# A change to a kernel

A Trainium2 kernel in Tile for eight cores. Each change is traced through the code before it is run; then its result is given, and at the end why.

## The inputs

From the reference program:

~~~python
kernel_name = 'mk_xattn_ffn_d2_seqx_r4_99bfd0'
~~~

The reference program's inputs, by name, type and shape, before any split over the cores:

~~~text
x: bfloat16 [8, 256, 256]
ctx_1024: bfloat16 [8, 256, 256]
L0_xattn_in_proj_w: bfloat16 [768, 256]
L0_xattn_in_proj_b: bfloat16 [768]
L0_xattn_out_w: bfloat16 [256, 256]
L0_xattn_out_b: bfloat16 [256]
L0_ffn_router_w: bfloat16 [16, 256]
L0_ffn_gate_up_w: bfloat16 [16, 256, 512]
L0_ffn_down_w: bfloat16 [16, 256, 256]
L0_ffn_shared_gate_w: bfloat16 [512, 256]
L0_ffn_shared_up_w: bfloat16 [512, 256]
L0_ffn_shared_down_w: bfloat16 [256, 512]
L1_xattn_Wq: bfloat16 [256, 256]
L1_xattn_bq: bfloat16 [256]
L1_xattn_Wk: bfloat16 [256, 256]
L1_xattn_bk: bfloat16 [256]
L1_xattn_Wv: bfloat16 [256, 256]
L1_xattn_bv: bfloat16 [256]
L1_xattn_Wo: bfloat16 [256, 256]
L1_xattn_bo: bfloat16 [256]
L1_ffn_W_router: bfloat16 [256, 8]
L1_ffn_b_router: bfloat16 [8]
L1_ffn_W1: bfloat16 [8, 256, 1024]
L1_ffn_b1: bfloat16 [8, 1024]
L1_ffn_W2: bfloat16 [8, 1024, 256]
L1_ffn_b2: bfloat16 [8, 256]
~~~

## The kernel

This version passes the check below. Parts that the changes do not touch are left out, as marked.

~~~python
import ml_dtypes
import numpy as np
import concourse.bass as bass
from concourse import mybir
BF = mybir.dt.bfloat16
F32 = mybir.dt.float32
F16 = mybir.dt.float16
I32 = mybir.dt.int32
A = mybir.AluOpType
ACT = mybir.ActivationFunctionType
AX = mybir.AxisListType
PS = bass.MemoryType.PSUM
ZLO, ZHI = 2.0**-60, 2.0**60
C0 = 64
# ... lines 15 to 17 left out
def fast_path(tc, nc, ins, wp, ap, tp, psM, cst, msk, zz, flg, acc1, cst_d, msk_d, io_d):
    PE, V, S, G = nc.tensor, nc.vector, nc.scalar, nc.gpsimd
    ident, tri, ones = cst[:, 0:128], cst[:, 128:256], cst[:, 256:384]
    def load(name, shape, src, eng=None, dt=BF, t=None):
        t = t if t is not None else wp.tile(shape, dt, name=name)
        (eng or nc.sync).dma_start(out=t[:], in_=src)
        return t
    def rows(n):
        return ins[n][:, :].rearrange("(b p) d -> p b d", p=128)
    warm = ap.tile([128, 1], F32, name="warm")
    neghalf = ap.tile([128, 1], F32, name="neghalf")
    hot = ap.tile([128, 512], BF, name="hot", tag="Pe00")
    V.memset(neghalf[:], -0.5)
    V.memset(hot[:], 0.0)
    tok = "o (b p) d -> p (o b) d"
    xb16 = load("xb16", [128, 2, 256], ins["x"][:, :, :].rearrange(tok, p=128))
    cx16 = load("cx16", [128, 2, 256], ins["ctx_1024"][:, :, :].rearrange(tok, p=128), S)
    load("cst", None, cst_d[:, :], S, t=cst)
    S.activation(out=warm[:], in_=neghalf[:], func=ACT.Exp)
    ipw = load("ipw", [128, 6, 256], rows("L0_xattn_in_proj_w"))
    br0 = load("br0", [6, 128], ins["L0_xattn_in_proj_b"][:].rearrange("(b p) -> b p", p=128))
    load("msk", None, msk_d[:, :], t=msk)
    ow0 = load("ow0", [128, 2, 256], rows("L0_xattn_out_w"))
    ob0 = load("ob0", [128, 256], ins["L0_xattn_out_b"][:].partition_broadcast(128))
    rw0 = load("rw0", [16, 256], ins["L0_ffn_router_w"][:, :])
    sg = load("sg", [128, 4, 256], rows("L0_ffn_shared_gate_w"))
    su = load("su", [128, 4, 256], rows("L0_ffn_shared_up_w"))
# ... lines 45 to 54 stand in the diff
        gu.append(load(f"gu{q}", [128, 4, 2, 512], ins["L0_ffn_gate_up_w"][4 * q : 4 * q + 4].rearrange("e (k p) f -> p e k f", p=128)))
    for q in range(4):
        dw.append(load(f"dw{q}", [128, 4, 2, 256], ins["L0_ffn_down_w"][4 * q : 4 * q + 4].rearrange("e (k p) f -> p e k f", p=128)))
    rw1 = load("rw1", [128, 2, 8], rows("L1_ffn_W_router"))
    rb1 = load("rb1", [1, 8], ins["L1_ffn_b_router"][:].unsqueeze(0))
    b2r = load("b2r", [8, 256], ins["L1_ffn_b2"][:, :])
    w1, w2 = [], []
    for e in range(8):
        wc = wp.tile([128, 4096], BF, name=f"wc{e}", tag=f"gu{e - 4}" if e > 4 else f"wc{e}")
        w1.append(wc[:, 0:2048].rearrange("p (k f) -> p k f", k=2))
        w2.append(wc[:, 2048:4096].rearrange("p (k f) -> p k f", k=8))
        nc.sync.dma_start(out=w1[e], in_=ins["L1_ffn_W1"][e].rearrange("(k p) f -> p k f", p=128))
        nc.sync.dma_start(out=w2[e], in_=ins["L1_ffn_W2"][e].rearrange("(k p) f -> p k f", p=128))
    def cp(eng, o, i):
        if eng is S:
            S.copy(out=o, in_=i)
        else:
            eng.tensor_copy(out=o, in_=i)
    def psum(shape, dt=F32):
        return psM.tile(shape, dt, name="mm", tag="mm")
    def tok_tile(nm, dt=BF, tag=None):
        return ap.tile([128, 2, 256], dt, name=nm, tag=tag or nm)
    def tgroup(dst, blocks, eng):
        pt = psum([128, len(blocks) * 128], BF)
        for i, b in enumerate(blocks):
            PE.transpose(pt[:, i * 128 : (i + 1) * 128], b, ident)
        cp(eng, dst, pt[:])
    def sqT(nm, w, eng):
        t = tok_tile(nm)
        tgroup(t[:], [w[:, b, k * 128 : (k + 1) * 128] for k in range(2) for b in range(2)], eng)
        return t
    def ln_a(xin, tb, nm):
        st = ap.tile([128, 6], F32, name=f"st{nm}{tb}")
# ... lines 88 to 95 stand in the diff
    def trans_tok(xn, xT, tb, eng):
        pt = psum([128, 2, 128], BF)
        for k in range(2):
            PE.transpose(pt[:, k, :], xn[:, tb, k * 128 : (k + 1) * 128], ident)
        cp(eng, xT[:, :, tb * 128 : (tb + 1) * 128], pt[:])
    def cols(t, base=0):
        return lambda k, ob: t[:, k, base + ob * 128 : base + ob * 128 + 128]
    def bias_k(bcols, nm):
        bm = ap.tile([128, 2, 2], F32, name="bm" + nm)
        G.tensor_tensor(out=bm[:], in0=msk[:, 0:2].unsqueeze(2).to_broadcast([128, 2, 2]), in1=bcols.unsqueeze(1).to_broadcast([128, 2, 2]), op=A.mult)
        return bm
    def k_mm(wk):
        pks = []
        for ob in range(2):
            pk = psum([128, 256])
            for k in range(2):
                PE.matmul(pk[:], lhsT=wk(k, ob), rhs=cT[:, k, :], start=(k == 0), stop=(k == 1))
            pks.append(pk)
        return pks
    def k_ev(pk, kk, ob, bm, bcols, eng):
        for p in range(2):
            if eng is S:
                S.activation(out=kk[p][:, ob, :], in_=pk[:], func=ACT.Identity, scale=msk[:, p : p + 1], bias=bm[:, p, ob : ob + 1])
            else:
                V.tensor_scalar(out=kk[p][:, ob, :], in0=pk[:], scalar1=bcols[:, ob : ob + 1], scalar2=msk[:, p : p + 1], op0=A.add, op1=A.mult)
    def v_proj(wv, vv, eng):
        pv = psum([128, 2, 256])
        for tb in range(2):
# ... lines 124 to 130 left out
    def out_const(woT, bcols, obc, nm):
        bvb = ap.tile([128, 2, 128], BF, name="bvb" + nm)
        G.tensor_copy(out=bvb[:], in_=bcols.unsqueeze(2).to_broadcast([128, 2, 128]))
        pc = psum([128, 256])
        for k in range(2):
            PE.matmul(pc[:], lhsT=bvb[:, k, :], rhs=woT[:, k, :], start=(k == 0), stop=(k == 1))
        cb = ap.tile([128, 256], F32, name="cb" + nm)
        V.tensor_tensor(out=cb[:], in0=pc[:], in1=obc[:], op=A.add)
        return cb
    def attn_out(po, on, tb, zi):
        rz = zz[:, zi * 16 : zi * 16 + 16]
        V.reciprocal(out=rz, in_=po[:, :, 16])
        V.tensor_tensor(out=on[:, tb, :].rearrange("p (h d) -> p h d", d=16), in0=po[:, :, 0:16], in1=rz.unsqueeze(2).to_broadcast([128, 16, 16]), op=A.mult)
    def proj(oT, woT, xres, xo, tb):
        py = psum([128, 256])
        for k in range(2):
            PE.matmul(py[:], lhsT=oT[:, k, tb * 128 : (tb + 1) * 128], rhs=woT[:, k, :], start=(k == 0), stop=(k == 1))
        V.tensor_tensor(out=xo[:, tb, :], in0=py[:], in1=xres[:, tb, :], op=A.add)
    ph = psum([128, 512])
    for i in range(7):
        PE.matmul(ph[:], lhsT=hot[:, 0:128], rhs=hot[:], start=True, stop=True)
    vv0, vv1 = v_tile("0"), v_tile("1")
    cT, xn0, xT0 = tok_tile("cT"), tok_tile("xn0"), tok_tile("xT0")
    mvs = [ln_a(xb16, tb, "0") for tb in range(2)]
    ln_b(xb16, xn0, 0, mvs[0])
    for tb in range(2):
        trans_tok(cx16, cT, tb, S)
# ... lines 158 to 165 stand in the diff
    bT0 = ap.tile([128, 6], F32, name="bT0")
    cp(V, bT0[:], pb[:])
    bm0 = bias_k(bT0[:, 2:4], "0")
    for tb in range(2):
        trans_tok(xn0, xT0, tb, (V, S)[tb])
    kk0 = [tok_tile(f"kk0{p}") for p in range(2)]
    pk = k_mm(cols(ipT, 256))
    k_ev(pk[0], kk0, 0, bm0, bT0[:, 2:4], V)
    k_ev(pk[1], kk0, 1, bm0, bT0[:, 2:4], S)
    Q0 = tok_tile("Q0")
    pq = []
    for ob in range(2):
        t = psum([128, 256])
        for k in range(2):
            PE.matmul(t[:], lhsT=cols(ipT)(k, ob), rhs=xT0[:, k, :], start=(k == 0), stop=(k == 1))
        pq.append(t)
    S.activation(out=Q0[:, 0, :], in_=pq[0][:], func=ACT.Identity, bias=bT0[:, 0:1])
    V.tensor_scalar(out=Q0[:, 1, :], in0=pq[1][:], scalar1=bT0[:, 1:2], scalar2=None, op0=A.add)
    def s_mm(sp, t, kk, Q, ob, p, c, ks, qs):
# ... lines 185 to 187 left out
    def half(w):
        return slice(w * 128, w * 128 + 128)
    on0, oT0, xn1, xT1 = tok_tile("on0"), tok_tile("oT0"), tok_tile("xn1"), tok_tile("xT1")
    x1, xr0 = tok_tile("x1", F32), tok_tile("xr0", F32)
    with tc.tile_pool(name="psS", bufs=2, space=PS) as psS:
        def s_tiles():
            return [psS.tile([128, 2, 512], F32, name="S", tag="S") for _ in range(2)]
        def exp(sp):
            e = tp.tile([128, 2, 512], BF, name="P")
            S.activation(out=e[:], in_=sp[:], func=ACT.Exp)
            return e
        def S0(sp, w, ts):
            for ob in range(2):
                for p in range(2):
                    for t in ts:
                        s_mm(sp, t, kk0, Q0, ob, p, (ob * 2 + p) * 128, half(w), half(w))
        def PV0(po, e, w, t):
            for j in (2 * t, 2 * t + 1):
                for ob in range(2):
                    for p in range(2):
                        c = (ob * 2 + p) * 128
                        h = ob * 8 + j * 2 + p
                        PE.matmul(po[:, h, :], lhsT=e[:, j % 2, c : c + 128], rhs=vv0[:, w, h, :], start=True, stop=True)
        spa = s_tiles()
        S0(spa, 0, (0, 1))
        ea = [exp(spa[0]), exp(spa[1])]
        for k in range(2):
            ipT_group(k, 4, 6, V)
# ... lines 216 to 257 stand in the diff
        def route_top(r, xT, rT, tb, bias):
            E = r.E
            pl = psum([128, E])
            if bias is not None:
                PE.matmul(pl[:], lhsT=ones[0:1, :], rhs=bias, start=True, stop=False)
            for k in range(2):
                PE.matmul(pl[:], lhsT=xT[:, k, half(tb)], rhs=rT[:, k, :], start=(k == 0 and bias is None), stop=(k == 1))
            return pl
        def route_init(E, nm):
            r = R()
# ... lines 268 to 276 left out
        def route_pick(r, pls, tbs, counts):
            E = r.E
            for tb in tbs:
                cp(V, r.lg[:, tb, :], pls[tb][:])
            for tb in tbs:
                V.max(out=r.mx[:, tb, :], in_=r.lg[:, tb, :])
            for tb in tbs:
                V.max_index(out=r.ix[:, tb, :], in_max=r.mx[:, tb, :], in_values=r.lg[:, tb, :])
            it = msk[:, 2 : 2 + E].unsqueeze(1).to_broadcast([128, 2, E])
            for tb in tbs:
                V.tensor_tensor(out=r.oh[:, tb], in0=it, in1=r.ix[:, tb, 0:2].unsqueeze(2).to_broadcast([128, 2, E]), op=A.is_equal)
            if counts:
                for tb in tbs:
                    V.tensor_tensor(out=r.gt[:, tb], in0=it, in1=r.ix[:, tb, 0:2].unsqueeze(2).to_broadcast([128, 2, E]), op=A.is_gt)
            for tb in tbs:
                V.tensor_tensor(out=r.mk[:, tb, :], in0=r.oh[:, tb, 0, :], in1=r.oh[:, tb, 1, :], op=A.add)
            if counts:
                for tb in tbs:
                    V.tensor_tensor(out=r.gm[:, tb, :], in0=r.gt[:, tb, 0, :], in1=r.gt[:, tb, 1, :], op=A.add)
        def route_pos(r, counts):
            pp = psum([128, 4, r.E])
            mks = [r.mk[:, t, :] for t in range(2)]
            gms = [r.gm[:, t, :] for t in range(2)] if counts else []
            seq = [[(tri, mks[0])], [(tri, mks[1]), (ones, mks[0])], [(ones, m) for m in mks], [(ones, m) for m in gms]]
            for i in range(2):
                seq[i] += [(ones, m) for m in gms]
            for i in range(4 if counts else 3):
                for n, (l, m) in enumerate(seq[i]):
                    PE.matmul(pp[:, i, :], lhsT=l, rhs=m, start=(n == 0), stop=(n == len(seq[i]) - 1))
            return pp
# ... lines 307 to 315 stand in the diff
        ioc = iota[:, 512:1536].rearrange("p (c e) -> p c e", e=16)
        Pe = [ap.tile([128, C0, 16], BF, name=f"Pe0{t}", tag=f"Pe0{t}") for t in range(2)]
        for tb in range(2):
            V.tensor_tensor(out=Pe[tb][:], in0=ioc, in1=pm0[:, tb, :].unsqueeze(1).to_broadcast([128, C0, 16]), op=A.is_equal)
        V.tensor_scalar(out=zz[:, 64:80], in0=pp0[:, 2, :], scalar1=-1.0, scalar2=C0 + 0.5, op0=A.mult, op1=A.add)
        g0 = ap.tile([128, 2, 16], F32, name="g0")
        g0b = ap.tile([128, 2, 16], BF, name="g0b")
        S.activation(out=g0[:], in_=r0.lg[:], func=ACT.Tanh, scale=0.5)
        G.tensor_scalar(out=g0b[:], in0=g0[:], scalar1=1.0, scalar2=0.5, op0=A.add, op1=A.mult)
        hs = ap.tile([128, 4, 256], BF, name="hs")
        sh = []
        def shared_mm(sb):
            ps = psum([128, 2, 256])
            for g, wT in enumerate((sgT, suT)):
                for k in range(2):
                    PE.matmul(ps[:, g, :], lhsT=wT[:, k, half(sb)], rhs=xT1[:, k, :], start=(k == 0), stop=(k == 1))
            th = tp.tile([128, 256], BF, name="ths")
            S.activation(out=th[:], in_=ps[:, 0, :], func=ACT.Silu)
            sh.append((th, ps))
# ... lines 335 to 357 stand in the diff
        def gate_up(q):
            ps = psS.tile([128, 4, 4, C0], F32, name="S", tag="S")
            for i in range(4):
                e = q * 4 + i
                for fb in range(4):
                    for k in range(2):
                        PE.matmul(ps[:, i, fb, :], lhsT=gu[q][:, i, k, fb * 128 : fb * 128 + 128], rhs=xg[:, k, e, :], start=(k == 0), stop=(k == 1))
            th = tp.tile([128, 4, 2, C0], BF, name="th")
            S.activation(out=th[:], in_=ps[:, :, 0:2, :], func=ACT.Silu)
            V.tensor_tensor(out=hT0[:, q * 4 : q * 4 + 4], in0=th[:], in1=ps[:, :, 2:4, :], op=A.mult)
        def down(g2, eng):
            py = psum([128, 2, 256])
            for g in range(2):
                for fb in range(2):
                    for i in range(2):
                        e = (g2 * 2 + g) * 2 + i
                        PE.matmul(py[64 * i : 64 * i + 64, g, :], lhsT=hT0[:, e, fb, :], rhs=dw[e // 4][:, e % 4, fb, :], start=(fb == 0), stop=(fb == 1))
            cp(eng, ys0[:, g2 * 2 : g2 * 2 + 2, :], py[:])
        pT0 = ap.tile([128, 8, 256], BF, name="pT0", tag="pT0")
        def pw_T(h, eng):
            pp = psum([128, 4, 256], BF)
            for g in range(4):
                for tb in range(2):
                    gg = h * 4 + g
                    for i in range(2):
                        PE.transpose(pp[64 * i : 64 * i + 64, g, half(tb)], Pw[tb][:, :, 2 * gg + i], ident)
            cp(eng, pT0[:, h * 4 : h * 4 + 4, :], pp[:])
        gate_up(0)
        V.tensor_tensor(out=Pw[0][:], in0=Pe[0][:], in1=g0b[:, 0, :].unsqueeze(1).to_broadcast([128, C0, 16]), op=A.mult)
        gate_up(1)
        V.tensor_tensor(out=Pw[1][:], in0=Pe[1][:], in1=g0b[:, 1, :].unsqueeze(1).to_broadcast([128, C0, 16]), op=A.mult)
# ... lines 389 to 442 stand in the diff
        def S1(sp, r, t):
            qb, ob = rounds[r]
            for p in range(2):
                for kb in range(2):
                    s_mm(sp, t, kk1, Q1, ob, p, (p * 2 + kb) * 128, half(kb), half(qb))
        def PV1(po, e, r, t):
            qb, ob = rounds[r]
            for j in (2 * t, 2 * t + 1):
                for p in range(2):
                    h = ob * 8 + j * 2 + p
                    for kb in range(2):
                        PE.matmul(po[:, h, :], lhsT=e[:, j % 2, (p * 2 + kb) * 128 : (p * 2 + kb) * 128 + 128], rhs=vv1[:, kb, h, :], start=(kb == 0), stop=(kb == 1))
        pos = [psum([128, 16, 17]) for _ in range(2)]
        sp = s_tiles()
# ... lines 457 to 463 stand in the diff
        for r in range(4):
            po = pos[rounds[r][0]]
            nsp, nes = None, []
            if r < 3:
                nsp = s_tiles()
            for t in range(2):
                if r < 3:
# ... lines 471 to 505 stand in the diff
    shp, base = {}, {}
    Pk = [ap.tile([128, 2, 512], BF, name=f"Pk{t}", tag=("Pe00", "Pe01")[t]) for t in range(2)]
    Pu = [ap.tile([128, 512], BF, name=f"Pu{t}", tag=("xn0", "xT0")[t]) for t in range(2)]
    for tb in range(2):
        for k in range(2):
            V.tensor_scalar(out=Pk[tb][:, k, :], in0=iota[:, 0:512], scalar1=sl[:, tb, k : k + 1], scalar2=None, op0=A.is_equal)
        V.tensor_tensor(out=Pu[tb][:], in0=Pk[tb][:, 0, :], in1=Pk[tb][:, 1, :], op=A.add)
    xgp = ap.tile([128, 2, 768], BF, name="xgp", tag="ipT")
    G.memset(xgp[:, :, 512:768], 0.0)
    pxs = [psE.tile([128, 512], F32, name="E", tag="E") for _ in range(2)]
    for tb in range(2):
        for db in range(2):
            PE.matmul(pxs[db][:], lhsT=xn3[:, tb, db * 128 : (db + 1) * 128], rhs=Pu[tb][:], start=(tb == 0), stop=(tb == 1))
    pys = [psum([128, 2, 256]) for _ in range(2)]
    for t in pys:
        S.activation(out=t[:].rearrange("p a b -> p (a b)"), in_=iota[:, 0:512], func=ACT.Copy)
    for en, eng in zip(ETS, (PE, S, V)):
        _, vals = nc.values_load_multi_w_load_instructions(nb[0:1, :], engines=[en], min_val=0, max_val=512, skip_runtime_bounds_check_because=WHY)
        base[en] = vals[8:16]
        shp[en] = [eng.shape_register(e) for e in range(8)]
        for e in range(0, 8, 4):
            eng.move_shape(shp[en][e : e + 4], [[(1, vals[i])] for i in range(e, e + 4)])
    tP, tS, tV = [shp[en] for en in ETS]
    bS, bV = base[ETS[1]], base[ETS[2]]
    cp(S, xgp[:, 0, 0:512], pxs[0][:])
    cp(V, xgp[:, 1, 0:512], pxs[1][:])
    yt1 = wp.tile([128, 2, 768], BF, name="yt1", tag="ipw")
    xge, hTs = [None] * 8, [None] * 8
    def grab(e):
        xge[e] = ap.tile([128, 2, 256], BF, name=f"xge{e}", tag=("Pw00", "Pw01", "on0", "oT0")[e % 4])
        V.tensor_copy(out=xge[e][:], in_=xgp[:, :, bass.ds(bV[e], 256)])
    def stage1(e):
        hT = hTs[e] = ap.tile([128, 8, 256], BF, name=f"hT1{e}", tag=("pT0", "ys0", "hT0")[e % 3])
        for f2 in range(4):
            ps = psE.tile([128, 2, 256], F32, name="E", tag="E")
            for i in range(2):
                fb = f2 * 2 + i
                for k in range(2):
# ... lines 544 to 550 stand in the diff
                    V.tensor_scalar(out=hT[:, fb, :].shape_from_register(tV[e]), in0=ps[:, i, :].shape_from_register(tV[e]), scalar1=b, scalar2=0.0, op0=A.add, op1=A.max)
    def stage2(e):
        py = pys[e % 2]
# ... lines 554 to 563 stand in the diff
    wbT = ap.tile([8, 2, 128], BF, name="wbT")
# ... lines 565 to 611 stand in the diff
    for e in range(8):
        if e + 2 < 8:
# ... lines 614 to 620 stand in the diff
        pp = psum([128, 2, 256], BF)
        for c in range(2):
            for db in range(2):
                o = (c2 * 2 + c) * 128
                PE.transpose(pp[:, c, db * 128 : (db + 1) * 128], yt1[:, db, o : o + 128], ident)
# ... lines 626 to 633 stand in the diff
    nc = tc.nc
    PE, V, S, G = nc.tensor, nc.vector, nc.scalar, nc.gpsimd
    PS = bass.MemoryType.PSUM
    ident = cst[:, 0:128]
    with (
        tc.tile_pool(name="sw", bufs=1) as wp,
        tc.tile_pool(name="sx", bufs=2) as xp,
        tc.tile_pool(name="sS", bufs=2, space=PS) as psS,
        tc.tile_pool(name="sM", bufs=2, space=PS) as psM,
        tc.tile_pool(name="sA", bufs=2, space=PS) as psA,
    ):
        def load(name, shape, src, pool=wp):
# ... lines 646 to 648 left out
        def rows(n):
            return ins[n][:, :].rearrange("(b p) d -> p b d", p=128)
        tok = "o (b p) d -> p (o b) d"
        xb = load("x", [128, 2, 256], ins["x"][:, :, :].rearrange(tok, p=128))
        cx = load("c", [128, 2, 256], ins["ctx_1024"][:, :, :].rearrange(tok, p=128))
        ipw = load("ipw", [128, 6, 256], rows("L0_xattn_in_proj_w"))
        ow0 = load("ow0", [128, 2, 256], rows("L0_xattn_out_w"))
        a1 = [load("a" + n, [128, 2, 256], rows("L1_xattn_" + n)) for n in ("Wq", "Wk", "Wv", "Wo")]
        sg = load("sg", [128, 4, 256], rows("L0_ffn_shared_gate_w"))
        su = load("su", [128, 4, 256], rows("L0_ffn_shared_up_w"))
        sd = load("sd", [128, 2, 512], rows("L0_ffn_shared_down_w"))
        rw0 = load("rw0", [16, 256], ins["L0_ffn_router_w"][:, :])
        rw1 = load("rw1", [128, 2, 8], rows("L1_ffn_W_router"))
        rb1 = load("rb1", [128, 8], ins["L1_ffn_b_router"][:].partition_broadcast(128))
        brow = wp.tile([70, 128], BF, name="s_brow")
# ... lines 664 to 670 left out
        ob0 = load("ob0", [128, 256], ins["L0_xattn_out_b"][:].partition_broadcast(128))
# ... lines 672 to 679 left out
        def sqT(nm, w, nb, nk=2):
            t = wp.tile([128, nk, nb * 128], BF, name="s_" + nm)
            tblocks([t[:, k, b * 128 : b * 128 + 128] for k in range(nk) for b in range(nb)], [w[:, b, k * 128 : k * 128 + 128] for k in range(nk) for b in range(nb)])
            return t
        bT = wp.tile([128, 72], F32, name="s_bT")
        pb = psM.tile([128, 72], BF, name="s_t", tag="t")
        PE.transpose(pb[:, 0:70], brow[:], cst[0:70, 0:70])
        PE.transpose(pb[:, 70:72], bq1[:], cst[0:2, 0:2])
        S.copy(out=bT[:], in_=pb[:])
        cT = sqT("cT", cx, 2)
        def norm(x, nm):
            st = wp.tile([128, 2, 6], F32, name="s_st" + nm)
            mv = wp.tile([128, 2, 2], F32, name="s_mv" + nm)
# ... lines 693 to 779 left out
        woT0 = sqT("woT0", ow0, 2)
        a1T = [sqT(f"a1T{i}", w, 2) for i, w in enumerate(a1)]
        sgT = sqT("sgT", sg, 4)
        suT = sqT("suT", su, 4)
        sdT = sqT("sdT", sd, 2, 4)
# ... lines 785 to 789 left out
        def cols(t, base=0):
            return lambda k, ob: t[:, k, base + ob * 128 : base + ob * 128 + 128]
        x1 = attention(norm(xb, "0"), cols(ipT), cols(ipT, 256), lambda k: ipT[:, k, 512:768], 0, 2, bv0, woT0, ob0, xb, 1, "0")
        xT1 = norm(x1, "1")
# ... lines 794 to 796 left out
        S.activation(out=wt[:], in_=lg[:], func=ACT.Tanh, scale=0.5)
        V.tensor_scalar(out=wt[:], in0=wt[:], scalar1=1.0, scalar2=0.5, op0=A.add, op1=A.mult)
        V.tensor_tensor(out=mk[:], in0=oh[:, 0], in1=oh[:, 1], op=A.add)
        V.tensor_tensor(out=wt[:], in0=wt[:], in1=mk[:], op=A.mult)
        x2 = wp.tile([128, 2, 256], F32, name="s_x2")
# ... lines 802 to 813 left out
        for half in range(2):
# ... lines 815 to 829 left out
        x3 = attention(norm(x2, "2"), cols(a1T[0]), cols(a1T[1]), lambda k: a1T[2][:, k, :], 70, 4, bv1, a1T[3], ob1, x2, 2, "1")
        xT3 = norm(x3, "3")
        lg, mx, oh = route(xT3, rw1, 8, rb1, "1")
        dx = wp.tile([128, 2], F32, name="s_dx")
        wk = wp.tile([128, 2, 2], F32, name="s_wk")
        V.tensor_tensor(out=dx[:], in0=mx[:, :, 1], in1=mx[:, :, 0], op=A.subtract)
        S.activation(out=dx[:], in_=dx[:], func=ACT.Exp)
        V.tensor_scalar(out=wk[:, 0, :], in0=dx[:], scalar1=1.0, scalar2=None, op0=A.add)
        V.reciprocal(out=wk[:, 0, :], in_=wk[:, 0, :])
        V.tensor_tensor(out=wk[:, 1, :], in0=dx[:], in1=wk[:, 0, :], op=A.mult)
        V.tensor_tensor(out=oh[:], in0=oh[:], in1=wk[:].unsqueeze(3).to_broadcast([128, 2, 2, 8]), op=A.mult)
        w1t = wp.tile([128, 2, 8], F32, name="s_w1t")
        V.tensor_tensor(out=w1t[:], in0=oh[:, 0], in1=oh[:, 1], op=A.add)
        with tc.For_i(0, 8) as e:
# ... lines 844 to 847 left out
            for f2 in range(4):
                ps = psS.tile([128, 2, 256], F32, name="s_s", tag="s")
                for f in range(2):
                    fb = f2 * 2 + f
                    for k in range(2):
                        PE.matmul(ps[:, f, :], lhsT=a[:, k, fb * 128 : fb * 128 + 128], rhs=xT3[:, k, :], start=(k == 0), stop=(k == 1))
                for f in range(2):
                    fb = f2 * 2 + f
# ... lines 856 to 863 left out
        G.tensor_copy(out=res[:], in_=x3[:])
def kernel(tc, ins, outs):
# ... lines 866 to 869 left out
    cst_np[:, 128:256] = np.triu(np.ones((128, 128)))
# ... lines 871 to 876 left out
    io_np = np.zeros((128, 1536), dtype=np.float16)
    io_np[:, 0:512] = np.arange(1, 513)
    io_np[:, 512:1536] = np.repeat(np.arange(1, 65), 16)
    cst_d = nc.inline_tensor(cst_np.astype(ml_dtypes.bfloat16), name="cst_tab")
    msk_d = nc.inline_tensor(msk_np, name="msk_tab")
    io_d = nc.inline_tensor(io_np, name="iota_tab")
    with tc.tile_pool(name="op", bufs=1) as op:
# ... lines 884 to 889 stand in the diff
            tc.tile_pool(name="wp", bufs=1) as wp,
            tc.tile_pool(name="ap", bufs=1) as ap,
            tc.tile_pool(name="tp", bufs=4) as tp,
            tc.tile_pool(name="psM", bufs=4, space=PS) as psM,
            tc.manual_schedule(),
        ):
            fast_path(tc, nc, ins, wp, ap, tp, psM, cst, msk, zz, flg, acc1, cst_d, msk_d, io_d)
# ... lines 897 to 908 stand in the diff
~~~

## The check

Each version is built for the chip and then run in the instruction-level simulator with its race detector on. The run must end, and the outputs must be finite and agree with the reference within bounds. A version can fail by a data race, a semaphore race, a deadlock, NaN or inf, wrong values, a read of memory that it has not written, or a refusal by the build. The simulator fills memory that was never written with NaN and refuses most reads of bytes that still belong to an earlier tile. Tile gives a tile its slot at its first write; tiles of one tag take their slots in the order in which the code first writes them, while other ready work may be reordered; a deadlock over slots is found when the kernel is built.

## Change 1, to the kernel above

~~~diff
--- before.py
+++ after.py
@@ -45,10 +45,11 @@
     iota = load("iota", [128, 1536], io_d[:, :], dt=F16)
     sd = load("sd", [128, 2, 512], rows("L0_ffn_shared_down_w"))
     w1aw = [load("a1" + n, [128, 2, 256], rows("L1_xattn_" + n)) for n in ("Wq", "Wk", "Wv", "Wo")]
-    brow = wp.tile([70, 128], BF, name="brow")
+    brow = wp.tile([6, 128], BF, name="brow")
+    brb = wp.tile([64, 128], BF, name="brb")
     for i, n in enumerate(("L1_xattn_bq", "L1_xattn_bk", "L1_xattn_bv")):
         nc.sync.dma_start(out=brow[2 * i : 2 + 2 * i, :], in_=ins[n][:].rearrange("(b p) -> b p", p=128))
-    nc.sync.dma_start(out=brow[6:70, :], in_=ins["L1_ffn_b1"][:, :].rearrange("e (b p) -> (e b) p", p=128))
+    nc.sync.dma_start(out=brb[:], in_=ins["L1_ffn_b1"][:, :].rearrange("e (b p) -> (e b) p", p=128))
     ob1 = load("ob1", [128, 256], ins["L1_xattn_bo"][:].partition_broadcast(128))
     gu, dw = [], []
     for q in range(4):
@@ -88,8 +89,7 @@
         mv = ap.tile([128, 2], F32, name=f"mv{nm}{tb}")
         V.bn_stats(out=st[:], in_=xin[:, tb, :])
         V.bn_aggr(out=mv[:], in_=st[:])
-        V.tensor_scalar(out=mv[:, 1:2], in0=mv[:, 1:2], scalar1=1e-5, scalar2=None, op0=A.add)
-        G.tensor_tensor(out=mv[:, 1:2], in0=mv[:, 1:2], in1=neghalf[:], op=A.pow)
+        G.scalar_tensor_tensor(out=mv[:, 1:2], in0=mv[:, 1:2], scalar=1e-5, in1=neghalf[:], op0=A.add, op1=A.pow)
         return mv
     def ln_b(xin, xn, tb, mv):
         V.tensor_scalar(out=xn[:, tb, :], in0=xin[:, tb, :], scalar1=mv[:, 0:1], scalar2=mv[:, 1:2], op0=A.subtract, op1=A.mult)
@@ -158,8 +158,8 @@
     ipT = ap.tile([128, 2, 768], BF, name="ipT", tag="ipT")
     def ipT_group(k, b0, b1, eng):
         tgroup(ipT[:, k, b0 * 128 : b1 * 128], [ipw[:, b, k * 128 : (k + 1) * 128] for b in range(b0, b1)], eng)
+    ln_b(xb16, xn0, 1, mvs[1])
     ipT_group(0, 0, 4, V)
-    ln_b(xb16, xn0, 1, mvs[1])
     ipT_group(1, 0, 4, S)
     pb = psum([128, 6], BF)
     PE.transpose(pb[:], br0[:], cst[0:6, 0:6])
@@ -216,42 +216,38 @@
         v_proj(lambda k: ipT[:, k, 512:768], vv0, V)
         spb = s_tiles()
         S0(spb, 1, (0,))
+        eb = [exp(spb[0])]
+        woT0 = sqT("woT0", ow0, V)
         po0 = psum([128, 16, 17])
         PV0(po0, ea[0], 0, 0)
-        eb = [exp(spb[0])]
+        cb0 = out_const(woT0, bT0[:, 4:6], ob0, "0")
+        for tb in range(2):
+            G.tensor_tensor(out=xr0[:, tb, :], in0=xb16[:, tb, :], in1=cb0[:], op=A.add)
         S0(spb, 1, (1,))
         PV0(po0, ea[1], 0, 1)
         eb.append(exp(spb[1]))
         attn_out(po0, on0, 0, 0)
-        woT0 = sqT("woT0", ow0, V)
-        cb0 = out_const(woT0, bT0[:, 4:6], ob0, "0")
-        for tb in range(2):
-            G.tensor_tensor(out=xr0[:, tb, :], in0=xb16[:, tb, :], in1=cb0[:], op=A.add)
-        trans_tok(on0, oT0, 0, V)
         po1 = psum([128, 16, 17])
         PV0(po1, eb[0], 1, 0)
-        proj(oT0, woT0, xr0, x1, 0)
+        trans_tok(on0, oT0, 0, V)
         PV0(po1, eb[1], 1, 1)
         S.activation(out=warm[:], in_=eb[1][:, 0, 0:1], func=ACT.Silu)
+        proj(oT0, woT0, xr0, x1, 0)
+        attn_out(po1, on0, 1, 1)
         mva = ln_a(x1, 0, "1")
-        attn_out(po1, on0, 1, 1)
-        trans_tok(on0, oT0, 1, S)
-        ln_b(x1, xn1, 0, mva)
-        proj(oT0, woT0, xr0, x1, 1)
-        mvb = ln_a(x1, 1, "1")
-        trans_tok(xn1, xT1, 0, S)
+        trans_tok(on0, oT0, 1, V)
         rT0 = ap.tile([128, 2, 16], BF, name="rT0")
         pr = psum([128, 2, 16], BF)
         for k in range(2):
             PE.transpose(pr[:, k, :], rw0[:, k * 128 : (k + 1) * 128], cst[0:16, 0:16])
         cp(S, rT0[:], pr[:])
+        proj(oT0, woT0, xr0, x1, 1)
+        ln_b(x1, xn1, 0, mva)
+        mvb = ln_a(x1, 1, "1")
+        trans_tok(xn1, xT1, 0, V)
         sgT = ap.tile([128, 2, 512], BF, name="sgT")
         tgroup(sgT[:], [sg[:, b, k * 128 : (k + 1) * 128] for k in range(2) for b in range(4)], S)
         ln_b(x1, xn1, 1, mvb)
-        suT = ap.tile([128, 2, 512], BF, name="suT")
-        psu = psum([128, 8, 128], BF)
-        for i in range(4):
-            PE.transpose(psu[:, i, :], su[:, i % 4, (i // 4) * 128 : (i // 4 + 1) * 128], ident)
         trans_tok(xn1, xT1, 1, V)
         class R:
             pass
@@ -307,9 +303,8 @@
         r0 = route_init(16, "0")
         pls = [route_top(r0, xT1, rT0, tb, None) for tb in range(2)]
         route_pick(r0, pls, (0, 1), False)
-        for i in range(4, 8):
-            PE.transpose(psu[:, i, :], su[:, i % 4, (i // 4) * 128 : (i // 4 + 1) * 128], ident)
-        cp(S, suT[:], psu[:].rearrange("p a b -> p (a b)"))
+        suT = ap.tile([128, 2, 512], BF, name="suT")
+        tgroup(suT[:], [su[:, b, k * 128 : (k + 1) * 128] for k in range(2) for b in range(4)], S)
         pp0 = route_pos(r0, False)
         pm0 = ap.tile([128, 2, 16], F16, name="pm0")
         V.tensor_tensor(out=pm0[:], in0=r0.mk[:], in1=pp0[:, 0:2, :], op=A.mult)
@@ -335,23 +330,29 @@
         def shared_ev(sb):
             th, ps = sh[sb]
             V.tensor_tensor(out=hs[:, sb, :], in0=th[:], in1=ps[:, 1, :], op=A.mult)
-        for sb in range(3):
-            shared_mm(sb)
+        bT = ap.tile([128, 6], F32, name="bT")
+        pb = psum([128, 6], BF)
+        PE.transpose(pb[:], brow[:], cst[0:6, 0:6])
+        cp(S, bT[:], pb[:])
+        bm1 = bias_k(bT[:, 2:4], "1")
+        a1T = [sqT("a1T0", w1aw[0], S), sqT("a1T1", w1aw[1], S)]
+        shared_mm(0)
         xg = ap.tile([128, 2, 16, C0], BF, name="xg0")
-        pxs = [psS.tile([128, 2, 8, C0], F32, name="S", tag="S") for _ in range(2)]
-        for tb in range(2):
-            for db in range(2):
-                for h in range(2):
-                    PE.matmul(pxs[db][:, h], lhsT=xn1[:, tb, db * 128 : (db + 1) * 128], rhs=Pe[tb][:, :, h * 8 : h * 8 + 8].rearrange("p c e -> p e c"), start=(tb == 0), stop=(tb == 1))
+        pxs = [[psum([128, 8, C0]) for _ in range(2)], [psS.tile([128, 8, C0], F32, name="S", tag="S") for _ in range(2)]]
         for h in range(2):
-            cp(S, xg[:, 0, h * 8 : h * 8 + 8, :], pxs[0][:, h])
-            cp(V, xg[:, 1, h * 8 : h * 8 + 8, :], pxs[1][:, h])
-        for sb in range(3):
-            shared_ev(sb)
-        sdT = ap.tile([128, 4, 256], BF, name="sdT")
-        tgroup(sdT[:], [sd[:, b, s * 128 : (s + 1) * 128] for s in range(4) for b in range(2)], S)
+            for tb in range(2):
+                for db in range(2):
+                    PE.matmul(pxs[h][db][:], lhsT=xn1[:, tb, db * 128 : (db + 1) * 128], rhs=Pe[tb][:, :, h * 8 : h * 8 + 8].rearrange("p c e -> p e c"), start=(tb == 0), stop=(tb == 1))
+            cp(S, xg[:, 0, h * 8 : h * 8 + 8, :], pxs[h][0][:])
+            cp(V, xg[:, 1, h * 8 : h * 8 + 8, :], pxs[h][1][:])
+        shared_ev(0)
+        shared_mm(1)
+        shared_ev(1)
+        shared_mm(2)
+        shared_ev(2)
         shared_mm(3)
         shared_ev(3)
+        sdT = ap.tile([128, 4, 256], BF, name="sdT")
         Pw = [ap.tile([128, C0, 16], BF, name=f"Pw0{t}", tag=f"Pw0{t}") for t in range(2)]
         hT0 = ap.tile([128, 16, 2, C0], BF, name="hT0", tag="hT0")
         ys0 = ap.tile([128, 8, 256], BF, name="ys0", tag="ys0")
@@ -389,54 +390,45 @@
         down(0, S)
         gate_up(2)
         pw_T(0, S)
+        tgroup(sdT[:], [sd[:, b, s * 128 : (s + 1) * 128] for s in range(4) for b in range(2)], S)
         gate_up(3)
         S.activation(out=warm[:], in_=hT0[:, 15, 0, 0:1], func=ACT.Exp)
         down(1, V)
-        pa0 = psum([128, 2, 256])
+        pw_T(1, S)
+        down(2, V)
+        pms = [psum([128, 256]) for _ in range(2)]
         for tb in range(2):
             for sb in range(4):
-                PE.matmul(pa0[:, tb, :], lhsT=hs[:, sb, half(tb)], rhs=sdT[:, sb, :], start=(sb == 0), stop=(sb == 3))
-        V.tensor_tensor(out=x1[:], in0=pa0[:], in1=x1[:], op=A.add)
-        pw_T(1, S)
-        down(2, V)
+                PE.matmul(pms[tb][:], lhsT=hs[:, sb, half(tb)], rhs=sdT[:, sb, :], start=(sb == 0), stop=False)
         down(3, S)
         x2, xr1 = tok_tile("x2", F32), tok_tile("xr1", F32, tag="xr0")
         xn2, xT2 = tok_tile("xn2"), tok_tile("xT2")
         Q1 = tok_tile("Q1", tag="Q0")
-        bT = ap.tile([128, 70], F32, name="bT")
-        mvs = []
-        pms = [psum([128, 256]) for _ in range(2)]
-        for tb in range(2):
+        kk1 = [tok_tile(f"kk1{p}", tag=f"kk0{p}") for p in range(2)]
+        def scat(tb):
             for g in range(8):
-                PE.matmul(pms[tb][:], lhsT=pT0[:, g, half(tb)], rhs=ys0[:, g, :], start=(g == 0), stop=(g == 7))
+                PE.matmul(pms[tb][:], lhsT=pT0[:, g, half(tb)], rhs=ys0[:, g, :], start=False, stop=(g == 7))
             V.tensor_tensor(out=x2[:, tb, :], in0=pms[tb][:], in1=x1[:, tb, :], op=A.add)
-            mvs.append(ln_a(x2, tb, "2"))
-        pb = psum([128, 70], BF)
-        PE.transpose(pb[:], brow[:], cst[0:70, 0:70])
-        cp(S, bT[:], pb[:])
-        bm1 = bias_k(bT[:, 2:4], "1")
-        a1T = [None] * 4
-        a1T[1] = sqT("a1T1", w1aw[1], S)
-        a1T[0] = sqT("a1T0", w1aw[0], S)
-        kk1 = [tok_tile(f"kk1{p}", tag=f"kk0{p}") for p in range(2)]
-        ln_b(x2, xn2, 0, mvs[0])
-        trans_tok(xn2, xT2, 0, V)
-        pk = k_mm(cols(a1T[1]))
-        for ob in range(2):
-            k_ev(pk[ob], kk1, ob, bm1, None, S)
-        ln_b(x2, xn2, 1, mvs[1])
-        trans_tok(xn2, xT2, 1, V)
-        def q1(tb):
+        def q1(tb, eng):
             t = psum([128, 2, 128])
             for ob in range(2):
                 for k in range(2):
                     PE.matmul(t[:, ob, :], lhsT=cols(a1T[0])(k, ob), rhs=xT2[:, k, half(tb)], start=(k == 0), stop=(k == 1))
             for ob in range(2):
                 V.tensor_scalar(out=Q1[:, ob, half(tb)], in0=t[:, ob, :], scalar1=bT[:, ob : ob + 1], scalar2=None, op0=A.add)
-        q1(0)
-        q1(1)
-        a1T[2] = sqT("a1T2", w1aw[2], V)
+        scat(0)
+        mva = ln_a(x2, 0, "2")
+        scat(1)
+        pk = k_mm(cols(a1T[1]))
+        for ob in range(2):
+            k_ev(pk[ob], kk1, ob, bm1, None, S)
+        a1T.append(sqT("a1T2", w1aw[2], S))
+        ln_b(x2, xn2, 0, mva)
+        mvb = ln_a(x2, 1, "2")
+        trans_tok(xn2, xT2, 0, V)
+        q1(0, V)
         v_proj(lambda k: a1T[2][:, k, :], vv1, V)
+        ln_b(x2, xn2, 1, mvb)
         on1, oT1, xn3, xT3 = tok_tile("on1"), tok_tile("oT1"), tok_tile("xn3", tag="xn1"), tok_tile("xT3", tag="xT1")
         x3 = tok_tile("x3", F32, tag="x1")
         rounds = [(qb, ob) for qb in range(2) for ob in range(2)]
@@ -457,7 +449,9 @@
         for t in range(2):
             S1(sp, 0, t)
         es = [exp(sp[0]), exp(sp[1])]
-        a1T[3] = sqT("a1T3", w1aw[3], V)
+        trans_tok(xn2, xT2, 1, V)
+        q1(1, V)
+        a1T.append(sqT("a1T3", w1aw[3], V))
         cb1 = out_const(a1T[3], bT[:, 4:6], ob1, "1")
         for tb in range(2):
             G.tensor_tensor(out=xr1[:, tb, :], in0=x2[:, tb, :], in1=cb1[:], op=A.add)
@@ -471,35 +465,37 @@
                     S1(nsp, r + 1, t)
                     nes.append(exp(nsp[t]))
                 PV1(po, es[t], r, t)
+                if r == 2 and t == 0:
+                    trans_tok(on1, oT1, 0, V)
+                if r == 2 and t == 1:
+                    proj(oT1, a1T[3], xr1, x3, 0)
+                    mva = ln_a(x3, 0, "3")
+                    ln_b(x3, xn3, 0, mva)
+                if r == 3 and t == 0:
+                    trans_tok(xn3, xT3, 0, V)
             if r == 1:
                 attn_out(pos[0], on1, 0, 2)
-            if r == 2:
-                trans_tok(on1, oT1, 0, V)
-                proj(oT1, a1T[3], xr1, x3, 0)
-                mva = ln_a(x3, 0, "3")
             es = nes
         r1 = route_init(8, "1")
         attn_out(pos[1], on1, 1, 3)
-        ln_b(x3, xn3, 0, mva)
-        trans_tok(xn3, xT3, 0, S)
+        pl0 = route_top(r1, xT3, rw1, 0, rb1[:])
         trans_tok(on1, oT1, 1, S)
-        pl0 = route_top(r1, xT3, rw1, 0, rb1[:])
+        route_pick(r1, [pl0], (0,), True)
         proj(oT1, a1T[3], xr1, x3, 1)
         mvb = ln_a(x3, 1, "3")
-        route_pick(r1, [pl0], (0,), True)
         ln_b(x3, xn3, 1, mvb)
-        trans_tok(xn3, xT3, 1, S)
+        trans_tok(xn3, xT3, 1, V)
         pl1 = route_top(r1, xT3, rw1, 1, rb1[:])
         route_pick(r1, [None, pl1], (1,), True)
         pp1 = route_pos(r1, True)
         oh1 = r1.oh
         nb = ap.tile([1, 16], I32, name="nb")
-        V.tensor_scalar(out=nb[:, 0:8], in0=pp1[0:1, 2, :], scalar1=1.0, scalar2=None, op0=A.max)
-        V.tensor_copy(out=nb[:, 8:16], in_=pp1[0:1, 3, :])
         so = ap.tile([128, 2, 2, 8], F32, name="so")
         sl = ap.tile([128, 2, 2], F32, name="sl")
         V.tensor_tensor(out=so[:], in0=oh1[:], in1=pp1[:, 0:2, :].unsqueeze(2).to_broadcast([128, 2, 2, 8]), op=A.mult)
+        V.tensor_scalar(out=nb[:, 0:8], in0=pp1[0:1, 2, :], scalar1=1.0, scalar2=None, op0=A.max)
         V.reduce_sum(out=sl[:], in_=so[:], axis=AX.X)
+        V.tensor_copy(out=nb[:, 8:16], in_=pp1[0:1, 3, :])
     psE = tc.alloc_tile_pool(name="psE", bufs=4, space=PS)
     WHY = "counts and bases of 256 tokens with two picks each: 0..512 by construction"
     ETS = (mybir.EngineType.PE, mybir.EngineType.Activation, mybir.EngineType.DVE)
@@ -544,7 +540,7 @@
                     PE.matmul(ps[:, i, :].shape_from_register(tP[e]), lhsT=w1[e][:, k, fb * 128 : fb * 128 + 128], rhs=xge[e][:, k, :].shape_from_register(tP[e]), start=(k == 0), stop=(k == 1))
             for i in range(2):
                 fb = f2 * 2 + i
-                b = bT[:, 6 + e * 8 + fb : 7 + e * 8 + fb]
+                b = bTb[:, e * 8 + fb : e * 8 + fb + 1]
                 if f2 % 2:
                     S.activation(out=hT[:, fb, :].shape_from_register(tS[e]), in_=ps[:, i, :].shape_from_register(tS[e]), func=ACT.Relu, bias=b)
                 else:
@@ -554,10 +550,11 @@
         for db in range(2):
             for fb in range(8):
                 PE.matmul(py[:, db, :].shape_from_register(tP[e]), lhsT=w2[e][:, fb, db * 128 : (db + 1) * 128], rhs=hTs[e][:, fb, :].shape_from_register(tP[e]), start=(fb == 0), stop=(fb == 7))
-        if e % 2:
+        if e % 2 or e == 4:
             S.copy(out=yt1[:, :, bass.ds(bS[e], 256)], in_=py[:])
         else:
             V.tensor_copy(out=yt1[:, :, bass.ds(bV[e], 256)], in_=py[:])
+    bTb = ap.tile([128, 64], F32, name="bTb")
     wk1 = ap.tile([128, 2, 2], F32, name="wk1")
     dx = ap.tile([128, 2], F32, name="dx")
     Pc = wp.tile([128, 2, 512], BF, name="Pc", tag="sg")
@@ -565,47 +562,46 @@
     we = ap.tile([128, 2, 2, 8], F32, name="we")
     wb = ap.tile([128, 2, 8], BF, name="wb")
     pT1 = wp.tile([128, 4, 256], BF, name="pT1", tag="su")
+    zc = ap.tile([128, 80], F32, name="zc")
+    bad = ap.tile([128, 80], BF, name="bad")
     def side(i):
         if i == 0:
+            pb = psum([128, 64], BF)
+            PE.transpose(pb[:], brb[:], cst[0:64, 0:64])
+            cp(S, bTb[:], pb[:])
+        elif i == 1:
             G.tensor_tensor(out=dx[:], in0=r1.mx[:, :, 1], in1=r1.mx[:, :, 0], op=A.subtract)
-            S.activation(out=dx[:], in_=dx[:], func=ACT.Exp)
-            G.tensor_scalar(out=wk1[:, :, 0], in0=dx[:], scalar1=1.0, scalar2=None, op0=A.add)
-            V.reciprocal(out=wk1[:, :, 0], in_=wk1[:, :, 0])
-            G.tensor_tensor(out=wk1[:, :, 1], in0=dx[:], in1=wk1[:, :, 0], op=A.mult)
+            S.activation(out=dx[:], in_=dx[:], func=ACT.Tanh, scale=0.5)
+            G.tensor_scalar(out=wk1[:, :, 1], in0=dx[:], scalar1=1.0, scalar2=0.5, op0=A.add, op1=A.mult)
+            G.tensor_scalar(out=wk1[:, :, 0], in0=dx[:], scalar1=-1.0, scalar2=-0.5, op0=A.add, op1=A.mult)
             G.tensor_tensor(out=we[:], in0=oh1[:], in1=wk1[:].unsqueeze(3).to_broadcast([128, 2, 2, 8]), op=A.mult)
             G.tensor_tensor(out=wb[:], in0=we[:, :, 0, :], in1=we[:, :, 1, :], op=A.add)
-        elif i in (1, 2):
-            tb = i - 1
-            Pj = tp.tile([128, 2, 512], BF, name="P")
-            for k in range(2):
-                V.tensor_scalar(out=Pj[:, k, :], in0=Pk[tb][:, k, :], scalar1=wk1[:, tb, k : k + 1], scalar2=None, op0=A.mult)
-            G.tensor_tensor(out=Pc[:, tb, :], in0=Pj[:, 0, :], in1=Pj[:, 1, :], op=A.add)
-        elif i == 3:
+            G.tensor_scalar(out=zc[:], in0=zz[:], scalar1=ZLO, scalar2=ZHI, op0=A.max, op1=A.min)
+            G.tensor_tensor(out=zc[:], in0=zz[:], in1=zc[:], op=A.subtract)
+            G.tensor_scalar(out=bad[:], in0=zc[:], scalar1=0.0, scalar2=None, op0=A.not_equal)
+            for tb in range(2):
+                Pj = tp.tile([128, 2, 512], BF, name="P")
+                for k in range(2):
+                    G.tensor_scalar(out=Pj[:, k, :], in0=Pk[tb][:, k, :], scalar1=wk1[:, tb, k : k + 1], scalar2=None, op0=A.mult)
+                G.tensor_tensor(out=Pc[:, tb, :], in0=Pj[:, 0, :], in1=Pj[:, 1, :], op=A.add)
+        elif i == 4:
             pw = psum([8, 2, 128], BF)
             for tb in range(2):
                 PE.transpose(pw[:, tb, :], wb[:, tb, :], ident)
             cp(S, wbT[:], pw[:])
-            pf = psum([1, 1])
-            zc = ap.tile([128, 80], F32, name="zc")
-            bad = ap.tile([128, 80], F32, name="bad")
-            bs = ap.tile([128, 1], BF, name="bs")
-            V.tensor_scalar(out=zc[:], in0=zz[:], scalar1=ZLO, scalar2=ZHI, op0=A.max, op1=A.min)
-            V.tensor_tensor(out=bad[:], in0=zz[:], in1=zc[:], op=A.not_equal)
-            with nc.allow_low_precision("a count of at most 80"):
-                V.reduce_sum(out=bs[:], in_=bad[:], axis=AX.X)
-            PE.matmul(pf[:], lhsT=bs[:], rhs=ones[:, 0:1], start=True, stop=True)
-            V.tensor_copy(out=flg[:], in_=pf[:])
-        elif i == 4:
-            pp = psum([128, 4, 256], BF)
-            for tb in range(2):
-                for c in range(4):
-                    PE.transpose(pp[:, c, half(tb)], Pc[:, tb, c * 128 : (c + 1) * 128], ident)
-            cp(S, pT1[:], pp[:])
-        elif i == 5:
-            pa1 = psum([128, 2, 256])
-            for tb in range(2):
-                PE.matmul(pa1[:, tb, :], lhsT=wbT[:, tb, :], rhs=b2r[:], start=True, stop=True)
-            V.tensor_tensor(out=x3[:], in0=pa1[:], in1=x3[:], op=A.add)
+            pf = psum([1, 80])
+            PE.matmul(pf[:], lhsT=ones[:, 0:1], rhs=bad[:], start=True, stop=True)
+            V.reduce_sum(out=flf[:], in_=pf[:], axis=AX.X)
+            V.tensor_copy(out=flg[:], in_=flf[:])
+        elif i in (6, 7):
+            tb = i - 6
+            pp = psum([128, 4, 128], BF)
+            for c in range(4):
+                PE.transpose(pp[:, c, :], Pc[:, tb, c * 128 : (c + 1) * 128], ident)
+            cp((S, V)[tb], pT1[:, :, half(tb)], pp[:])
+    flf = ap.tile([1, 1], F32, name="flf")
+    side(0)
+    side(1)
     grab(0)
     grab(1)
     stage1(0)
@@ -614,7 +610,8 @@
             grab(e + 2)
         if e < 7:
             stage1(e + 1)
-        side(e)
+        if e > 1:
+            side(e)
         stage2(e)
     ys = wp.tile([128, 4, 256], BF, name="ys", tag="sd")
     for c2 in range(2):
@@ -626,8 +623,9 @@
         cp((S, V)[c2], ys[:, c2 * 2 : c2 * 2 + 2, :], pp[:])
     for tb in range(2):
         pm = psE.tile([128, 256], F32, name="E", tag="E")
+        PE.matmul(pm[:], lhsT=wbT[:, tb, :], rhs=b2r[:], start=True, stop=False)
         for c in range(4):
-            PE.matmul(pm[:], lhsT=pT1[:, c, half(tb)], rhs=ys[:, c, :], start=(c == 0), stop=(c == 3))
+            PE.matmul(pm[:], lhsT=pT1[:, c, half(tb)], rhs=ys[:, c, :], start=False, stop=(c == 3))
         V.tensor_tensor(out=acc1[:, tb, :], in0=pm[:], in1=x3[:, tb, :], op=A.add)
     psE.release()
 def safe_path(tc, ins, res, cst, msk):
@@ -884,6 +882,7 @@
         zz = op.tile([128, 80], F32, name="zz")
         flg = op.tile([1, 1], I32, name="flg")
         acc1 = op.tile([128, 2, 256], BF, name="acc1")
+        every = [op.tile([128, 8, 256], BF, name=f"every{i}") for i in range(2)]
         cst = op.tile([128, 384], BF, name="cst")
         msk = op.tile([128, 18], F32, name="msk")
         with (
@@ -897,12 +896,11 @@
         unsafe = nc.values_load(flg[0:1, 0:1], min_val=0, max_val=16384, skip_runtime_bounds_check_because="a count of at most 128 x 80 flags by construction")
         with tc.If(unsafe > 0):
             safe_path(tc, ins, acc1, cst, msk)
-        every = op.tile([128, 8, 512], BF, name="every")
-        mf = acc1[:].rearrange("p a b -> p (a b)")
-        with tc.collective(replica_groups=[list(range(8))], shared_outs=[every[:]], sems=1) as cc:
-            (recv,) = cc.sems
-            cc.remote_dma_broadcast_einops(every[:], mf, remote_sem=recv, repeat="R p f -> S p R f")
-            cc.wait_inc(recv, 16, acquire=[every[:]])
-        ev = every[:].rearrange("p r (b d) -> p r b d", b=2)
-        for i, eng in enumerate((nc.sync, nc.scalar)):
-            eng.dma_start(out=out[4 * i : 4 * i + 4].rearrange("r (b p) d -> p r b d", p=128), in_=ev[:, 4 * i : 4 * i + 4])
+        with tc.collective(replica_groups=[list(range(8))], shared_outs=[t[:] for t in every], sems=2) as cc:
+            for i in range(2):
+                cc.remote_dma_broadcast_einops(every[i][:], acc1[:, i, :], remote_sem=cc.sems[i], repeat="R p f -> S p R f")
+            for i in range(2):
+                cc.wait_inc(cc.sems[i], 16, acquire=[every[i][:]])
+        for i in range(2):
+            for h, eng in enumerate((nc.sync, nc.scalar)):
+                eng.dma_start(out=out[4 * h : 4 * h + 4, i * 128 : i * 128 + 128, :].rearrange("r p d -> p r d"), in_=every[i][:, 4 * h : 4 * h + 4, :])
~~~

### Trace

1. The hunks, in order.
   - a) `brow` shrinks from `[70, 128]` to `[6, 128]`; a new `brb [64, 128]` takes the L1 biases b1.
   - b) `ln_a`: a V add and a G pow become one `G.scalar_tensor_tensor`.
   - c) `ln_b(xb16, xn0, 1, ...)` moves above `ipT_group(0, 0, 4, V)`.
   - d) Attention 0: `woT0`, `cb0` and `xr0` come earlier, transposes change engine, and the `psu` bank goes.
   - e) `suT` is built by one `tgroup` after `route_pick`.
   - f) Shared FFN and gather: `bT`, `bm1`, `a1T[0:2]` come here; `pxs` becomes two mm tiles and two S tiles; `shared_mm`/`shared_ev` alternate.
   - g) `sdT` is written after `pw_T(0, S)`; the shared down product accumulates in `pms` with the scatter; layer 1 projections are reordered.
   - h) Attention 1: token half 1 of Q1 is made after the first scores; `on1`, `x3`, `xn3` work moves into rounds 2 and 3.
   - i) Routing 1 order; `nb` writes interleave with `so`, `sl`.
   - j) MoE 1: `bTb`, `side`, tanh weights, the flag sum, expert 4 evacuated by S, b2 folded into `pm`.
   - k) `every` becomes two tiles, with two broadcasts on two semaphores and four output DMAs.

2. Biases. The loop writes `brow[2 * i : 2 + 2 * i, :]` for i = 0, 1, 2: rows 0-1, 2-3, 4-5, all six. `PE.transpose(pb[:], brow[:], cst[0:6, 0:6])` gives `[128, 6]`, and `bT[:, 2:4]` is bk, `bT[:, 4:6]` bv, as before. For b1, `brb` is filled by one DMA in (e b) order. Old column 6 + e*8 + fb is now e*8 + fb; e = 0, fb = 0 reads 0; e = 3, fb = 5 reads 29; e = 7, fb = 7 reads 63. Is `bTb` written before `stage1(0)`? `side(0)` precedes `grab(0)` and ends with `cp(S, bTb[:], pb[:])`. Closed. `safe_path` makes its own `s_brow`.

3. `G.scalar_tensor_tensor(... scalar=1e-5, in1=neghalf[:], op0=A.add, op1=A.pow)` computes (var + 1e-5)^-0.5, the old value. Operands are SBUF `[128, 1]` F32, no PSUM, which GpSimd could not reach. `A.pow` already ran on G as a tensor_tensor. The Trainium skill does not say whether this form exists on GpSimd; a small build risk remains.

4. Attention 0 slots (mm, four banks). `woT0` takes one and frees at its V copy; `po0` stays until `attn_out(po0, on0, 0, 0)`; `pc` of `out_const` frees at its V add. `po1`, the transpose tile and `py` make three live at most. `proj(..., 0)` reads `oT0` half 0, written by `trans_tok(on0, oT0, 0, V)` two lines above, and `xr0`, written by G earlier still. `mva` precedes `ln_b(x1, xn1, 0, mva)`; `trans_tok(xn1, xT1, 0, V)` follows. Each read has its writer in front.

5. `suT`: the old index i gave b = i % 4, k = i // 4; the new list runs k outside, b inside, so the same layout. Eight 128-column BF blocks are 2048 bytes, one bank. The slot once held by `psu` across routing is now free.

6. Gather. At `pxs`, `shared_mm(0)` holds one mm bank until `shared_ev(0)`; the two `pxs[0]` tiles of 8 * 64 * 4 = 2048 bytes make three. `pxs[1]` tiles use tag S, whose two-bank slots are sized by the larger tile. For h = 0 each bank receives tb = 0 with start, tb = 1 with stop; the copies write `xg[:, db, 0:8]`; h = 1 writes 8:16. All 16 experts are filled before `gate_up(0)`. Could alternating shared tiles deadlock? `shared_ev(1)` precedes `shared_mm(2)`, so one shared bank is live. Closed. `sh[sb]` is appended in order 0 to 3.

7. The merged accumulation. `pms[tb]` gets four matmuls, `start=(sb == 0), stop=False`, then eight with `start=False`. Could another `start` clear its bits in between? Per the Trainium skill's PSUM page, a first_mm clears the whole bank it writes, on the quadrants written. `down(3, S)` lies between, but each live mm tile has its own padded bank, so its starts touch another. `pms` tiles stay live to the adds in `scat`. Sum: x2 = shared + routed + x1, formerly x1 was updated by shared first; the same value. `hs` blocks 0-3 and `sdT` are written earlier; `ys0[6:8]` by `down(3, S)` before `scat(0)`.

8. Slots there: `pms` two, `down(3)` a third, released by its S copy. `scat(0)` and `scat(1)` release both `pms` tiles before `k_mm` asks for two. No cycle. `kk1`, `Q1`, `xr1` reuse the tags of `kk0`, `Q0`, `xr0`, whose last reads are in layer 0. `a1T` is a two-item list, then appended: index 2 is Wv before `v_proj` reads `a1T[2]`, index 3 is Wo before `out_const(a1T[3], ...)`.

9. Is Q1 half 1 ready when needed? `rounds` is (0,0), (0,1), (1,0), (1,1). `S1(sp, 0, t)` reads `half(qb)` = half 0, written by `q1(0, V)`. qb = 1 is first used by `S1(nsp, 2, t)` at r = 1; `q1(1, V)` precedes the loop. Keys come from `cT`, not xT2. Closed.

10. Rounds. `attn_out(pos[0], on1, 0, 2)` ends r = 1; its transpose is at r = 2, t = 0; `proj`, `ln_a`, `ln_b` at t = 1; `xT3` half 0 at r = 3, t = 0, before `route_top(r1, xT3, rw1, 0, ...)`. `pos` takes two banks, the transpose and `py` the rest. After `attn_out(pos[1])`, `pl0`, a transpose and `py` fit. Tags xn1 and xT1 were last read by the gather and `shared_mm(3)`.

11. `side`. Second weight: (tanh(d/2) + 1) * 0.5 = sigmoid(d); first: (tanh(d/2) - 1) * -0.5 = 1 - sigmoid(d). Both equal the old softmax of two. `bad` is 1 where zz minus its clamp is nonzero: 0 gives -2^-60, inside values give 0. zz columns 0-63 come from four `attn_out` calls, 64-79 from `pp0`, all before `side(1)`. `pf` is `[1, 80]`, summed over X into F32 `flf`, then cast to `flg`; no low-precision sum is left. `flf` is assigned before any call of `side`.

12. Banks in MoE 1: `pys` holds two mm tiles; `side(4)` uses `pw` and `pf`, `side(6)` and `side(7)` one each. The loop calls `side(e)` for e > 1, so 4, 6, 7 all happen; 2, 3, 5 do nothing by design. `pT1` halves 0 and 1 and `wbT` are written before the last loop. `Pc` and `pT1` take tags sg and su after those were transposed.

13. Expert 4 on S: `bS[4]` exists because `base[en] = vals[8:16]` for each engine. The overlapping 256-column writes of `yt1` must land in expert order; 3, 4, 5 now share S, and 2 to 3 and 5 to 6 cross engines as earlier pairs did, on one tile whose writes Tile orders.

14. b2: `pm` starts with the `wbT`/`b2r` matmul, K = 8, then c = 0 to 3 with start False, stop at 3. x3 is no longer altered, so the sum is unchanged.

15. Exchange. `every[i]` is `[128, 8, 256]` BF, 4 KiB each, 8 KiB in all as before and in the same pool. Could increments of the two broadcasts mix? Each uses `cc.sems[i]` and its own wait of 16 with `acquire=[every[i][:]]`. The output slice `i * 128 : i * 128 + 128` with "r p d -> p r d" places block b = i, the old (b p) order. Ranks 0-3 and 4-7 cover all eight.

16. Other SBUF growth is a few hundred bytes. No certain fault was found. The riskiest new access is the split accumulation in `pms`, closed by `start=False` in `scat` and the separate bank; what remains open is the GpSimd form in `ln_a`. Forecast: it passes.

Verdict before the run: it passes the check (chance of passing: 83 in 100).

### Result

The version was refused by the build.

~~~text
ValueError: I-229: Engine Pool is invalid for TensorScalarPtr instruction. Must be DVE. A scalar_tensor_tensor runs only on the Vector engine (DVE), and the compiler refuses the program. Use nc.vector.scalar_tensor_tensor
~~~

## Trying a fix

Step 3 left this form open, and the build refuses it: I-229 names Pool as invalid for TensorScalarPtr, which is the `G.scalar_tensor_tensor` in `ln_a`. A repair needs the add and the power as instructions that Pool accepts, so that the work stays off V as the change intended.

~~~diff
--- before.py
+++ after.py
@@ -90,5 +90,6 @@
         V.bn_stats(out=st[:], in_=xin[:, tb, :])
         V.bn_aggr(out=mv[:], in_=st[:])
-        G.scalar_tensor_tensor(out=mv[:, 1:2], in0=mv[:, 1:2], scalar=1e-5, in1=neghalf[:], op0=A.add, op1=A.pow)
+        G.tensor_scalar(out=mv[:, 1:2], in0=mv[:, 1:2], scalar1=1e-5, scalar2=None, op0=A.add)
+        G.tensor_tensor(out=mv[:, 1:2], in0=mv[:, 1:2], in1=neghalf[:], op=A.pow)
         return mv
     def ln_b(xin, xn, tb, mv):
~~~

The add becomes a `G.tensor_scalar` with immediates, as `g0b` already uses, and the `G.tensor_tensor` power ran before the change. Tile orders the two accesses to `mv`, and no tile is added. The main risk is hidden: `side(1)` newly gives `G.tensor_scalar` the pointer scalar `wk1`, and newly puts max, min and not_equal on Pool, any of which the build may refuse. That risk is moderate. Chance of passing: 83 in 100.

The patched version was refused by the build.

~~~text
AssertionError: tensor_scalar on nc.gpsimd: op0=not_equal and op1=bypass must each be one of bypass, add, subtract, mult, max, min, is_equal, is_gt, is_ge, is_le, is_lt, the Pool engine's TENSOR_SCALAR op set (neuron-cc: NCC_IXCG966 "Instruction engine check failed (Pool)"; a bit-vector op pair is a Vector-engine-only form there, NCC_IBIR766). not_equal and the bit-vector ops run on nc.vector.tensor_scalar; divide, pow, mod and abs_max on neither engine's tensor_scalar
~~~

### A second try, on top of the first

The I-229 refusal in `ln_a` is gone, and a fault that it hid now shows. The new message says that `tensor_scalar` on `nc.gpsimd` takes only a listed set of operations, and `not_equal` is outside it. The change brought this about with `G.tensor_scalar(out=bad[:], in0=zc[:], scalar1=0.0, scalar2=None, op0=A.not_equal)` in `side(1)`. The lines in front of it, `max` with `min` and a `G.tensor_tensor` subtract, were already accepted. A repair has to give 1 wherever `zc` is not zero, NaN included. The Vector engine has this very operation, so moving that one line keeps the values, while the clamp, the difference and the `Pc` products stay on G. The other printed `G.tensor_scalar` lines use only `add`, `mult`, `max` and `min`, all in the set.

~~~diff
--- before.py
+++ after.py
@@ -580,5 +580,5 @@
             G.tensor_scalar(out=zc[:], in0=zz[:], scalar1=ZLO, scalar2=ZHI, op0=A.max, op1=A.min)
             G.tensor_tensor(out=zc[:], in0=zz[:], in1=zc[:], op=A.subtract)
-            G.tensor_scalar(out=bad[:], in0=zc[:], scalar1=0.0, scalar2=None, op0=A.not_equal)
+            V.tensor_scalar(out=bad[:], in0=zc[:], scalar1=0.0, scalar2=None, op0=A.not_equal)
             for tb in range(2):
                 Pj = tp.tile([128, 2, 512], BF, name="P")
~~~

The message itself names `nc.vector.tensor_scalar` as the place for `not_equal`. `zc` and `bad` are SBUF tiles, no bank or tile is added, and Tile orders V after the subtract on G and the `pf` matmul after V. V waits for G there, but G's chain at that point needs nothing that V issues later, so no cycle arises. What remains is the line just behind, `G.tensor_scalar` with the pointer scalar `wk1`, and the unrun exchange and bank orders. Chance of passing: 80 in 100.

The patched version passed the check.

The run confirms both refusals gone, and that pointer scalar `wk1`, the bank orders and the exchange pass the check; the patched version was not run on a chip. The patch cures the fault. It gives up the comparison on GpSimd, so V waits there for G's subtract. `is_equal` is in the message's set, so G could compare with it and invert the result by `mult` and `add`. The two patches also give up the fusion in `ln_a`: the add and the power are two instructions again, both on G.

## Why change 1 failed

Two engine rules decide the case, and both come from the messages: a `scalar_tensor_tensor` is a Vector-engine form whatever its operators, and `tensor_scalar` on GpSimd takes a fixed set of operators that lacks `not_equal`. Neither depends on values or order. Before the change, `ln_a` issued its add on V and its power as a `G.tensor_tensor`, and the comparison was `V.tensor_tensor` with `op=A.not_equal`, so each ran in a form that its engine takes.

On a chip. The build refuses this version, so no program exists and nothing reaches a chip.

The trace in hindsight. Step 3 quoted the right line, checked memory and the arithmetic, and wrote "`A.pow` already ran on G as a tensor_tensor". That shows that GpSimd accepts the power in a two-tensor instruction; it says nothing about another instruction that happens to use the same operator. The step then left "a small build risk", and step 16 listed it as open, yet the forecast was 83 for a pass.

The printed diff gave the warning: this is the only printed place where `scalar_tensor_tensor` appears, so no engine had been shown to accept that form. The Trainium skill's VectorE page lists `scalar_tensor_tensor` in its section on Vector instructions, which hints at the engine without settling it.

Step 11 missed the second fault. It checked the arithmetic of `bad` but did not ask whether GpSimd takes `A.not_equal` in a `tensor_scalar`, which the earlier kernel ran on V as a tensor_tensor. Step 16 then left open only the form in `ln_a`. The first refusal hid this one, because the build stopped at `ln_a`; the second run settled it. The patched version keeps the count as step 11 computed it, with the comparison on V.

Step 4 has a slip that does not bear on the result: `trans_tok(on0, oT0, 0, V)` stands three lines above `proj(oT0, woT0, xr0, x1, 0)`, not two. The order that it infers is right.

To carry over. When a change fuses two instructions into `scalar_tensor_tensor`, check the engine that issues it: the build accepts it on DVE only. An ALU operator that already runs on GpSimd inside `tensor_tensor` does not show that the fused form may run there. When a change moves a `tensor_scalar` to GpSimd, check each operator against that engine's set too: `not_equal` is not in it.
